# A change to a kernel

A Trainium2 kernel in raw Bass. Each change is traced through the code before it is run; then its result is given, and at the end why.

## The inputs

The reference program's inputs, by name, type and shape:

~~~text
x: float32 [16, 128, 256]
ctx_1024: float32 [16, 128, 256]
mask_1x1xSxS2_ik0: int32 [1, 1, 128, 128]
mask_BxS2_bk0: bool [16, 128]
L0_xattn_wq_w: float32 [256, 256]
L0_xattn_wq_b: float32 [256]
L0_xattn_wk_w: float32 [256, 256]
L0_xattn_wk_b: float32 [256]
L0_xattn_wv_w: float32 [256, 256]
L0_xattn_wv_b: float32 [256]
L0_xattn_out_w: float32 [256, 256]
L0_xattn_out_b: float32 [256]
L0_ffn_w_gate: float32 [8, 256]
L0_ffn_w1: float32 [8, 256, 128]
L0_ffn_w2: float32 [8, 128, 256]
L0_ffn_w3: float32 [8, 256, 128]
L0_ffn_sw1: float32 [256, 256]
L0_ffn_sw2: float32 [256, 256]
L0_ffn_sw3: float32 [256, 256]
L0_ffn_expert_bias: float32 [8]
L1_ffn_router_kernel_DE: float32 [256, 8]
L1_ffn_kernel_gating_EDF: float32 [8, 256, 512]
L1_ffn_kernel_up_EDF: float32 [8, 256, 512]
L1_ffn_kernel_down_EFD: float32 [8, 512, 256]
L2_xattn_Wq: float32 [256, 256]
L2_xattn_bq: float32 [256]
L2_xattn_Wk: float32 [256, 256]
L2_xattn_bk: float32 [256]
L2_xattn_Wv: float32 [256, 256]
L2_xattn_bv: float32 [256]
L2_xattn_Wo: float32 [256, 256]
L2_xattn_bo: float32 [256]
L2_ffn_kernel: float32 [256, 256]
L2_ffn_bias: float32 [256]
L2_ffn_a: float32 [256, 16]
L2_ffn_b: float32 [16, 256]
L3_xattn_Wk1: float32 [256, 256]
L3_xattn_Wq1: float32 [256, 256]
L3_xattn_Wv1: float32 [256, 256]
L3_xattn_Wk2: float32 [256, 256]
L3_xattn_Wq2: float32 [256, 256]
L3_xattn_Wv2: float32 [256, 256]
L3_xattn_W1: float32 [256, 256]
L3_xattn_b1: float32 [256]
L3_xattn_W2: float32 [256, 256]
L3_xattn_b2: float32 [256]
L3_xattn_gamma: float32 [256]
L3_xattn_beta: float32 [256]
L3_ffn_gate_w: float32 [8, 256]
L3_ffn_w1: float32 [8, 1024, 256]
L3_ffn_w2: float32 [8, 256, 1024]
L3_ffn_w3: float32 [8, 1024, 256]
~~~

## The kernel

This version passes the check below. Parts that the changes do not touch are left out, as marked.

~~~python
from contextlib import ExitStack
import concourse.bass as bass
from concourse import mybir
P = 128
TILES = 16
T = 4
GROUPS = TILES // T
STREAMS = 2
TS = T // STREAMS
FIRST = TILES - T
D = 256
KC = D // P
H = 16
HD = D // H
E = 8
NTOK = TILES * P
CAP = NTOK
SLOT = 128
REGION = CAP // SLOT
MOE_TILES = 2 * NTOK // SLOT + E - 1
SPARE = E * REGION
ROW = D + 4
# ... lines 23 to 31 left out
I32 = mybir.dt.int32
U32 = mybir.dt.uint32
# ... lines 34 to 36 left out
AX = mybir.AxisListType.X
RMAX = bass.bass_isa.ReduceOp.max
ds = bass.ds
PRIMED = 2
# ... lines 41 to 50 left out
        self.ring = 0
        self.acc = 0
    def phase(self, keys, turns, ring=None, side=(), unit_ring=UNIT_RING):
        if ring is not None:
            self.ring, self.acc = ring, 0
        per, table = [0] * 8, {}
# ... lines 57 to 70 left out
        plan = {key: (b, base, per[b], k) for key, (b, base, k) in table.items()}
# ... lines 72 to 74 left out
def job(plan, key, turn):
    b, base, per, k = plan[key]
    return b, turn * per + (base + k + 1)
class Waits:
    def __init__(self, engine):
        self.engine = engine
        self.plan = self.turn = None
    def at_least(self, sem, plan, key, turn, more):
        b, n = job(plan, key, turn)
        _, base, _, k = plan[key]
# ... lines 85 to 87 left out
        if self.had.get(b, -1) < base + k + more:
            self.had[b] = base + k + more
            self.engine.wait_ge(sem[b], n + more)
# ... lines 91 to 93 left out
TURN_AT, LOGITS_AT, EXP_AT, PAIR_AT, RANKS_AT = 1, 3, 5, 9, 9
# ... lines 95 to 101 stand in the diff
    pre = bp.phase([("wab", 0), ("wab", 1), ("bo",)], 1)
# ... lines 103 to 105 left out
        order = []
# ... lines 107 to 172 left out
    LOOPS = MOE_TILES // 2
# ... lines 174 to 177 left out
        for kind, turns in kinds:
# ... lines 179 to 181 left out
    moe = {}
    moe[1] = moe_plan(HIDS[1])
# ... lines 184 to 207 left out
    moe[3] = moe_plan(HIDS[3])
    ctx = ExitStack()
    with ctx:
        def sb(name, shape, dt=F32):
            return ctx.enter_context(nc.sbuf_tensor(name, shape, dt))
        sems = {}
        def sem(name):
            if name not in sems:
                sems[name] = ctx.enter_context(nc.semaphore(name))
            return sems[name]
# ... lines 218 to 226 stand in the diff
# ... lines 227 to 240 left out
# ... lines 241 to 251 stand in the diff
        kEO = BIG[:, 0:2048].rearrange("p (c a n) -> p c a n", c=KC, a=2)
# ... lines 253 to 255 left out
        ZERO = sb("zero", [P, ROW])
# ... lines 257 to 263 stand in the diff
        LGA = sb("router0_logits", [P, TILES * E])
# ... lines 265 to 269 left out
        AO = sb("att_rows", [P, T, D])
        aT = sb("att_cols", [P, KC, T * P])
# ... lines 272 to 276 left out
        EXTRA = sb("extra", [P, 3072])
# ... lines 278 to 289 left out
        small = sb("small", [P, 16, T * E])
# ... lines 291 to 294 left out
        FLAT = sb("flat_place", [P, TILES * 2])
        RANK = sb("rank", [P, T, E])
        OH = sb("onehot", [P, T, 2, E])
        OHT = sb("onehot_t", [P, T, 2, E])
        SEL = sb("selected", [P, T, E], BF16)
        base = sb("list_len", [P, E])
        lens_i = sb("lens_i", [P, E], I32)
# ... lines 302 to 317 stand in the diff
        tile_r = sb("tile_region", [1, MOE_TILES], I32)
# ... lines 319 to 337 left out
        NX = V0[:, :, :, :].rearrange("p t h n -> p (t h n)")[:, 640:640 + T * ROW].rearrange("p (t n) -> p t n", t=T)
# ... lines 339 to 342 left out
        WB = [BIG[:, 6144 * u:6144 * (u + 1)] for u in range(2)]
# ... lines 344 to 356 left out
        HR = BIG[:, 5248:6272].rearrange("p (a n) -> p a n", a=2 * T)
# ... lines 358 to 365 stand in the diff
        YS = AO[:, 0:2, :]
# ... lines 367 to 374 left out
        R3 = BIG[:, 8192:9216].rearrange("p (t n) -> p t n", t=T)
# ... lines 376 to 382 stand in the diff
            return buf[:, :, u * TS * P:(u + 1) * TS * P]
        def per_chunk(ps):
            return ps[:, :].rearrange("p (c n) -> p c n", c=KC)
        def per_tile(ps, n=D):
# ... lines 387 to 401 left out
        xg = lambda g, t: X[:, ds((T * g + t) * D, D)]
# ... lines 403 to 405 left out
        def rep(ap, n, at=1):
            s = list(ap.shape)
            return ap.unsqueeze(at).to_broadcast(s[:at] + [n] + s[at:])
# ... lines 409 to 416 left out
# ... lines 417 to 424 stand in the diff
# ... lines 425 to 432 left out
        def _(sp):
# ... lines 434 to 447 left out
            for g in range(1, GROUPS):
# ... lines 449 to 455 stand in the diff
                    sp.wait_ge(bank_full[b], n + 1)
                    sp.dma_start(CG[:, :, :], ctx_in[g * T:(g + 1) * T, :, :].rearrange("t p n -> p t n")).then_inc(sem("ctx_loaded"), 16)
                def rows_gone(count):
# ... lines 459 to 466 stand in the diff
# ... lines 467 to 471 left out
# ... lines 472 to 479 stand in the diff
                h = HIDS[layer] // P // 2
                split = KC * 4 * h * P
                def load_up(u, j):
                    e = sp.value_load(tile_e[0:1, ds(j, 1)], min_val=0, max_val=E - 1)
                    sp.dma_start(WB[u][:, 0:split], wsrc[ds(e, 1), :, 0:split].rearrange("a p n -> p (a n)")).then_inc(sem(f"up_loaded{u}"), 16)
                def load_down(u, j):
                    e = sp.value_load(tile_e[0:1, ds(j, 1)], min_val=0, max_val=E - 1)
# ... lines 487 to 515 stand in the diff
                    if more:
# ... lines 517 to 520 left out
# ... lines 521 to 527 stand in the diff
                        load_rows(0, 2 * i + 4)
                        filled(plan, turn, ("up", 1, h - 1))
# ... lines 530 to 536 stand in the diff
# ... lines 537 to 543 left out
                if layer == 1:
                    sp.sem_inc(sem("norm_rows_free"), 1)
                pair(start, 0, 0, False, True)
# ... lines 547 to 554 stand in the diff
            for dst, src in w3loads:
# ... lines 556 to 563 stand in the diff
                sp.dma_start(CG[:, :, :], ctx_in[g * T:(g + 1) * T, :, :].rearrange("t p n -> p t n")).then_inc(sem("ctx_loaded"), 16)
            def rows_free(g):
                sp.wait_ge(sem("rows_sent"), 16 * 2 * T * (g + GROUPS))
                sp.sem_inc(sem("norm_rows_free"), 1)
            def rows_out(g):
# ... lines 569 to 579 stand in the diff
# ... lines 580 to 587 left out
        def _(pe):
# ... lines 589 to 653 left out
                pe.wait_ge(sem("normed"), 2 * g + 1)
# ... lines 655 to 713 left out
                pe.wait_ge(sem("normed"), 2 * g + 2)
# ... lines 715 to 776 left out
            def experts(layer, i, kind, turn, before, before_turn):
# ... lines 778 to 786 left out
                for s in steps:
# ... lines 788 to 794 stand in the diff
# ... lines 795 to 820 left out
            def turned_rows(plan, turn, u, rows):
                ps, b = fill(plan, turn, ("xsT", u))
                for c in range(KC):
                    last = pe.transpose(ps[:, c * P:(c + 1) * P], rows[:, u, c * P:(c + 1) * P], ident[:, :])
                last.then_inc(bank_full[b], 1)
# ... lines 826 to 1038 left out
            list_ranks(j2, 0, GROUPS - 1)
# ... lines 1040 to 1046 stand in the diff
                experts(layer, LOOPS, "end", 0, loop, LOOPS - 2)
# ... lines 1048 to 1059 left out
        def _(act):
# ... lines 1061 to 1153 left out
            def experts(layer, i, kind, turn):
                steps, plan = moe[layer][kind]
                h = HIDS[layer] // P // 2
                for s in steps:
                    if s[0] == "up":
                        ps, b = full(plan, turn, s)
                        act.activation(SG[:, b, :], ps[:, 0:256], ACT.Silu).then_inc(sem("silu_slots"), 1)
# ... lines 1161 to 1173 stand in the diff
                    act.activation(dst, per_chunk(ps), ACT.Copy, scale=scale).then_inc(bank_empty[b], 1)
# ... lines 1175 to 1297 left out
        def _(dve):
            step = [0, 0, 0]
            turn_of = [0]
            def d(ins):
                ins.then_inc(sem("dve_step"), 1)
                step[2] += 1
                return ins
            def settle(but=0):
                dve.wait_ge(sem("dve_step"), turn_of[0] * step[1] + (step[0] + step[2] - but))
            def alone():
                dve.sem_inc(sem("dve_passed"), 1)
            def enter(turn, per):
                turn_of[0], step[1], step[2] = turn, per, 0
# ... lines 1311 to 1320 left out
            def tt(o, a, b, op):
                return dve.tensor_tensor(o, a, b, op)
# ... lines 1323 to 1332 left out
            def norm_apply(src, dst, count, last=None, which=range(T), stream=""):
                dve.wait_ge(sem("rstd" + stream), count)
                for t in which:
                    i = dve.tensor_scalar(dst(t), src(t), MV[:, t, 0:1], RS[:, t:t + 1], ALU.subtract, ALU.mult)
                    if t < which[-1] or last is None:
                        d(i)
                    else:
                        i.then_inc(sem(last + stream), 1)
# ... lines 1341 to 1366 left out
            def phase1(g, listed):
# ... lines 1368 to 1397 left out
# ... lines 1398 to 1404 stand in the diff
                    tt(xg(g, t), xg(g, t), ps[:, 0:D], ALU.add).then_inc(bank_empty[b], 1)
# ... lines 1406 to 1588 left out
            def layer1_rows_out(g, powers):
                def out_stats():
                    settle()
                    alone()
# ... lines 1593 to 1599 stand in the diff
# ... lines 1600 to 1614 left out
            def list_weights(plan, plan_turn, g, turn, of_probs):
# ... lines 1616 to 1653 left out
                def chosen():
# ... lines 1655 to 1659 left out
                def difference():
                    settle()
# ... lines 1662 to 1668 stand in the diff
                def first():
                    settle()
                    d(dve.reciprocal(small[:, 6, 0:T], small[:, 5, 0:T]))
# ... lines 1672 to 1692 stand in the diff
                def lengthen():
                    settle()
                    ps, b = full(plan, plan_turn, ("rk",))
                    tt(base[:, :], base[:, :], ps[:, T * E:(T + 1) * E], ALU.add).then_inc(bank_empty[b], 1)
                    d(tt(sm(11), sm(10), rep(region0[:, :], T), ALU.add))
                def of_choice():
                    settle()
                    d(tt(OHT[:, :, :, :], OH[:, :, :, :], rep(sm(11), 2, 2), ALU.mult))
                def slots():
                    settle()
# ... lines 1703 to 1719 stand in the diff
                d(dve.tensor_scalar(r(0), base[:, :], float(SLOT - 1), None, ALU.add))
# ... lines 1721 to 1748 left out
                d(dve.scalar_tensor_tensor(wide[:, 5, 0:J], w(0)[:, :, E - 1], float(SPARE), wide[:, 4, 0:J], ALU.mult, ALU.add))
# ... lines 1750 to 1764 stand in the diff
                steps, plan = moe[layer][kind]
# ... lines 1766 to 1780 stand in the diff
                        n += 1
                        ps, b = full(plan, turn, s)
                        dve.wait_ge(sem("silu_slots"), i * (2 * h) + (first + n))
                        tt(HT[:, u, 2 * c:2 * c + 2, :], ps[:, 256:512].rearrange("p (c n) -> p c n", c=2),
                           SG[:, b, :].rearrange("p (c n) -> p c n", c=2), ALU.mult).then_inc(bank_empty[b], 1)
# ... lines 1786 to 1838 stand in the diff
# ... lines 1839 to 1843 left out
                def stt(o, a, scalar, b, op0, op1):
                    return dve.scalar_tensor_tensor(o, a, scalar, b, op0, op1)
# ... lines 1846 to 1877 left out
                def add_to_x(u, name, n):
                    dve.wait_ge(sem(f"x_biased_s{u}"), 2 * g + n)
                    ps, b = full(plan, turn, (name, u))
# ... lines 1881 to 1892 stand in the diff
                    dve.wait_ge(sem("rstd_q"), g + 1)
                    for u in streams:
                        for t in of(u):
                            i = dve.tensor_scalar(XN[:, t, :], xg(g, t), MVQ[:, t, 0:1], RSQ[:, t:t + 1], ALU.subtract, ALU.mult)
                            if t < of(u)[-1]:
# ... lines 1898 to 1905 stand in the diff
# ... lines 1906 to 1908 left out
                places = Pieces([] if prev is None else list_places(plan, turn, prev, prev + GROUPS, False)).some
# ... lines 1910 to 1967 left out
                def add_out(u):
# ... lines 1969 to 1973 left out
# ... lines 1974 to 1983 stand in the diff
# ... lines 1984 to 2059 left out
            def straight(body):
                step[1] = 0
                body()
                step[0], step[2] = step[0] + step[2], 0
# ... lines 2064 to 2069 left out
            def last_rows():
# ... lines 2071 to 2074 left out
                places = Pieces(list_places(jr0, 0, former, former, True)).some
                routed_start(late.some, weights)
# ... lines 2077 to 2083 stand in the diff
                        late.some(1)
# ... lines 2085 to 2091 left out
                first = Pieces(layer1_pieces(last, 2 * last + 2, GROUPS + 1, range(1)) + layer1_rows_out(last, 2 * last + 3))
                first.until("end")
# ... lines 2094 to 2100 stand in the diff
            straight(quantized_weight)
# ... lines 2102 to 2104 left out
            straight(lambda: phase3(j3, 0, 1, 2, 0, (j3a, 0)))
# ... lines 2106 to 2112 stand in the diff
            def alone():
                pool.sem_inc(sem("pool_passed"), 1)
            def power(count, stream=""):
                pool.wait_ge(sem("variance" + stream), count)
                pool.tensor_tensor(RS[:, :], VE[:, :], neg_half[:, :], ALU.pow).then_inc(sem("rstd" + stream), 1)
            def powers(count):
# ... lines 2119 to 2123 left out
                pool.wait_ge(sem("normed"), 2 * g + 1)
# ... lines 2125 to 2127 left out
            def x_bias_streams(g, name, count, which):
                for u in range(STREAMS):
                    pool.wait_ge(sem(f"{name}_s{u}"), count)
                    alone()
                    xx = xstream(g, u).rearrange("p (t n) -> p t n", t=TS)
                    pool.tensor_tensor(xx, xx, rep(row_bias[:, which, :], TS), ALU.add).then_inc(sem(f"x_biased_s{u}"), 1)
# ... lines 2134 to 2154 stand in the diff
                    power(2 * prev + 1, "_l1")
                power(2 * g + 2)
                if sent == 0:
                    pool.wait_ge(sem("lists_zeroed"), 16 * zrows.shape[0])
# ... lines 2159 to 2171 left out
            def phase3(g, following, prev):
# ... lines 2173 to 2181 stand in the diff
                    pool.wait_ge(sem(f"n1_raw_s{u}"), g + 1)
                    pool.tensor_tensor(n1, n1, rep(row_bias[:, GAM, :], TS), ALU.mult).then_inc(sem("n1_scaled"), 1)
                    pool.wait_ge(sem("n1_scaled"), 2 * g + (u + 1))
                    pool.tensor_tensor(n1, n1, rep(row_bias[:, BET, :], TS), ALU.add).then_inc(sem(f"n1_ready_s{u}"), 1)
                powers(6 * g + 4)
# ... lines 2187 to 2196 stand in the diff
                if following is not None:
# ... lines 2198 to 2201 left out
            def k(ins):
                ins.then_inc(c, 1)
                cn[0] += 1
            def kwait():
                pool.wait_ge(c, cn[0])
            for b in range(8):
                pool.sem_inc(bank_full[b], 1)
                pool.sem_inc(bank_empty[b], 1)
# ... lines 2210 to 2216 stand in the diff
            k(pool.memset(tri[:, :], 1.0))
# ... lines 2218 to 2226 left out
            for e in range(E):
                k(pool.memset(region0[:, e:e + 1], float(e * CAP)))
# ... lines 2229 to 2235 stand in the diff
            k(pool.iota(dist_i, [[-1, P]], base=0, channel_multiplier=1))
# ... lines 2237 to 2244 left out
            sel(causal16[:, :, :], [[1, H], [-1, H]], 0, 0, -1e30)
# ... lines 2246 to 2251 stand in the diff
            kwait()
            pool.affine_select(out=head_of[:, :], in_=head_of[:, :], pattern=[[HD, 8]], compare_op=ALU.is_ge, fill=0.0,
                               base=HD - 1, channel_multiplier=-1).then_inc(sem("masks_built"), 1)
# ... lines 2255 to 2258 left out
# ... lines 2259 to 2275 stand in the diff
                alone()
                pool.indirect_dma_start(out=out_rows, out_offset=bass.IndirectOffsetOnAxis(ap=SLOTI[:, u:u + 1], axis=0),
                                        in_=YS[:, u, :], in_offset=None, compute_op=ALU.add).then_inc(sem(f"y_added{u}"), 16)
                pool.wait_ge(sem(f"y_added{u}"), 16 * (n + 1))
                pool.sem_inc(sem(f"rows_added{u}"), 1)
            start, loop, end = (moe[3][kind][1] for kind in ("start", "loop", "end"))
# ... lines 2282 to 2314 left out
    up = np.concatenate([A[F + "w3"], A[F + "sw3"].T.reshape(D, 2, HID0).transpose(1, 0, 2)])
# ... lines 2316 to 2319 left out
    def experts(gate, up, down):
        hid = gate.shape[2]
        gu = np.concatenate([gate, up], axis=2).reshape(E, KC, P, 2 * hid).transpose(0, 2, 1, 3).reshape(E, P, -1)
        dn = down.reshape(E, hid // P, P, D).transpose(0, 2, 1, 3).reshape(E, P, -1)
        return np.concatenate([gu, dn], axis=2)
# ... lines 2325 to 2334 left out
~~~

## The check

Each version is built for the chip and then run in the instruction-level simulator with its race detector on. The run must end, and the outputs must be finite and agree with the reference within bounds. A version can fail by a data race, a semaphore race, a deadlock, NaN or inf, wrong values, a read of memory that it has not written, or a refusal by the build. The simulator fills memory that was never written with NaN and refuses most reads of bytes that still belong to an earlier tile.

## Change 1, to the kernel above

~~~diff
--- before.py
+++ after.py
@@ -95,7 +95,7 @@
 LATE = range(1, T)
 LAST_SHIFT = 1
 END = "end"
-STEPS = {"moe3": 14, "last": 16}
+STEPS = {"moe1": 14, "moe3": 12, "last": 16}
 def build(nc, ins, out):
     x_in, ctx_in, mask_qk, mask_bk = ins["x"], ins["ctx"], ins["mask_qk"], ins["mask_bk"]
     bp = BankPlan()
@@ -218,9 +218,8 @@
         bank = [ctx.enter_context(nc.psum_tensor(f"bank{b}", [P, 512], F32)) for b in range(8)]
         bank_full = [sem(f"bank_full{b}") for b in range(8)]
         bank_empty = [sem(f"bank_empty{b}") for b in range(8)]
-        xs_dram = nc.dram_tensor("expert_rows_in", ((SPARE + 1) * SLOT, D), F32, kind="Internal").ap()
-        xs3_dram = nc.dram_tensor("expert_rows_in3", ((SPARE + 1) * SLOT, ROW), F32, kind="Internal").ap()
-        ys_dram = nc.dram_tensor("expert_rows_out", ((SPARE + 1) * SLOT, D), F32, kind="Internal").ap()
+        xs_dram = nc.dram_tensor("expert_rows_in", ((SPARE + 1) * SLOT, ROW), F32, kind="Internal").ap()
+        y1_dram = nc.dram_tensor("rows_by_choice", (2 * NTOK + P, D), F32, kind="Internal").ap()
         X = sb("x_stream", [P, TILES * D])
         ident = sb("ident", [P, P])
         identb = sb("ident_bf16", [P, P], BF16)
@@ -241,11 +240,7 @@
         keymask8 = sb("keymask8", [P, TILES * P // 4], I32)
         Wr0 = sb("w_router0", [P, KC, E])
         Wr = {1: sb("w_router1", [P, KC, E]), 3: sb("w_router3", [P, KC, E])}
-        IDX = sb("slot_index", [P, TILES * 2], U32)
         IDXG = sb("slot_index_group", [P, T * 2], U32)
-        IDXP = sb("slot_index_gather", [P, 2, T * 2], U32)
-        CW = sb("combine_weight", [P, TILES * 2])
-        CWP = sb("combine_weight_group", [P, T * 2])
         WREG = sb("weights", [P, 9984])
         BIG = sb("work", [P, 12288])
         KB, SB = 3, 4
@@ -257,7 +252,7 @@
         CG = sb("ctx_rows", [P, T, D])
         CG2 = sb("ctx_rows_layer1", [P, T, D])
         CG2D = sb("ctx_rows_by_dim", [P, T, D])
-        NA = sb("norm_rows_layer1", [P, T, D])
+        NA = sb("norm_rows_layer1", [P, T, ROW])
         PRDA = sb("products_dve", [P, 4 * H * HD])
         PAR = sb("head_parity", [P, 2])
         CKM = sb("k_bias_by_parity", [P, KC, 2])
@@ -302,16 +297,17 @@
         t8 = sb("tile8", [P, 6, E])
         jrow_i = BIG[:, 4096:4096 + MOE_TILES * E].bitcast(I32)
         token_i = BIG[:, 4096 + MOE_TILES * E:4096 + MOE_TILES * E + TILES].bitcast(I32)
-        dump_i = BIG[:, 4096 + MOE_TILES * E + TILES:4096 + MOE_TILES * E + TILES + 1].bitcast(I32)
-        place_i = BIG[:, 4096 + MOE_TILES * E + TILES + 1:4096 + MOE_TILES * E + TILES + 2].bitcast(I32)
+        dump_i = BIG[:, 4096 + MOE_TILES * E + TILES:4096 + MOE_TILES * E + TILES + 2].bitcast(I32)
+        place_i = BIG[:, 4096 + MOE_TILES * E + TILES + 2:4096 + MOE_TILES * E + TILES + 3].bitcast(I32)
         TOKEN = sb("token_number", [P, TILES])
-        DUMP = sb("spare_row", [P, 1])
+        DUMP = sb("spare_row", [P, 2])
+        NTOKS = sb("token_count", [P, 1])
         PLACE = sb("place_in_tile", [P, 1])
         TILE_EV = sb("tile_expert_and_rows", [P, MOE_TILES, 2])
         INFO = sb("slot_info", [P, 2, 6])
         SLOTW = sb("slot_weight", [P, 2])
         SLOTI = sb("slot_token", [P, 2], U32)
-        SLOTT = sb("slot_work", [P, 2, 3])
+        SLOTT = sb("slot_work", [P, 2, 4])
         LAB = sb("lora_product", [P, KC, D])
         jrow = sb("jrow", [P, MOE_TILES * E])
         tile_e = sb("tile_expert", [1, MOE_TILES], I32)
@@ -358,8 +354,7 @@
         HS = BIG[:, 6272:6336]
         EO = BIG[:, 6336:6592]
         wide = SPAN[:, :, :].rearrange("p h k -> p (h k)")[:, 0:6 * MOE_TILES * E].rearrange("p (a n) -> p a n", a=6)
-        XS = aT[:, 0, :].rearrange("p (u n) -> p u n", u=2)
-        XS3 = aT[:, :, :].rearrange("p c n -> p (c n)")[:, 0:2 * ROW].rearrange("p (u n) -> p u n", u=2)
+        XS = aT[:, :, :].rearrange("p c n -> p (c n)")[:, 0:2 * ROW].rearrange("p (u n) -> p u n", u=2)
         xsT = xT[:, :, :].rearrange("p c (u n) -> p u c n", u=4)
         SG = SPAN[:, 0:12, :].rearrange("p (b a) k -> p b (a k)", b=len(RING))
         HT = EXTRA[:, 0:2048].rearrange("p (u c n) -> p u c n", u=2, c=8)
@@ -376,7 +371,7 @@
         hT3 = BIG[:, 9216:10240].rearrange("p (c n) -> p c n", c=KC)
         hTt = BIG[:, 10240:11264].rearrange("p (c n) -> p c n", c=KC)
         N2B = BIG[:, 11264:12288].rearrange("p (t n) -> p t n", t=T)
-        YA = [buf[:, 0:2 * T * D].rearrange("p (a n) -> p a n", n=D) for buf in (EXTRA, BIG)]
+        YA = EXTRA[:, 0:2 * T * D].rearrange("p (k n) -> p k n", k=2)
         def tiles(buf, u):
             return buf[:, u * TS:(u + 1) * TS, :]
         def cols_of(buf, u):
@@ -417,8 +412,6 @@
         w3loads = [(W3[n], ins["w3" + n]) for n in L3N] + [(KER, ins["kernel"]), (WVV[:, :, 0:D], ins["w3v3"])]
         ZCHUNK = 43
         zrows = xs_dram.rearrange("(a p r) d -> a p (r d)", p=P, r=ZCHUNK)
-        zrows3 = xs3_dram.rearrange("(a p r) d -> a p (r d)", p=P, r=ZCHUNK)
-        yrows = ys_dram.rearrange("(a p r) d -> a p (r d)", p=P, r=ZCHUNK)
         def score_products(tt, dst, t, k):
             nk = PAIRBLK[k]
             q = NQ[:, t, :].rearrange("p (h d) -> p h d", h=H)
@@ -449,7 +442,7 @@
                 load_x(g, "x_loaded")
             sp.wait_ge(sem("zero_set"), 1)
             for i in range(zrows.shape[0]):
-                sp.dma_start(zrows[i, :, :].rearrange("p (r d) -> p r d", d=D), rep(ZERO[:, 0:D], ZCHUNK)).then_inc(sem("lists_zeroed"), 16)
+                sp.dma_start(zrows[i, :, :].rearrange("p (r d) -> p r d", d=ROW), rep(ZERO[:, :], ZCHUNK)).then_inc(sem("lists_zeroed"), 16)
             def ctx_loads():
                 def next_ctx1(g):
                     b, n = job(jv[g - 1], ("cT", 1), 0)
@@ -459,8 +452,6 @@
                     sp.wait_ge(sem("rows_sent"), 16 * 2 * T * count)
                     sp.sem_inc(sem("norm_rows_free"), 1)
                 next_ctx1(1)
-                for i in range(zrows3.shape[0]):
-                    sp.dma_start(zrows3[i, :, :].rearrange("p (r d) -> p r d", d=ROW), rep(ZERO[:, :], ZCHUNK)).then_inc(sem("lists3_zeroed"), 16)
                 next_ctx1(2)
                 for g in range(1, GROUPS):
                     sp.wait_ge(sem("shifted16"), g)
@@ -472,8 +463,6 @@
                     sp.wait_ge(sem("normed_l1"), g)
                     load_ctx2(CG2D, ins["ctx_by_dim"], g, "ctx2_by_dim_loaded")
                 rows_gone(GROUPS - 1)
-                for i in range(yrows.shape[0]):
-                    sp.dma_start(yrows[i, :, :].rearrange("p (r d) -> p r d", d=D), rep(ZERO[:, 0:D], ZCHUNK)).then_inc(sem("results_zeroed"), 16)
             def experts(layer):
                 wsrc = ins[f"moe{layer}"]
                 width = wsrc.shape[2]
@@ -487,29 +476,14 @@
                     sp.dma_start(WB[u][:, split:width], wsrc[ds(e, 1), :, split:width].rearrange("a p n -> p (a n)")).then_inc(sem(f"down_loaded{u}"), 16)
                 def load_rows(u, j):
                     r = sp.value_load(tile_r[0:1, ds(j, 1)], min_val=0, max_val=SPARE)
-                    if layer == 1:
-                        sp.dma_start(XS[:, u, :], xs_dram[ds(r * SLOT, SLOT), :]).then_inc(sem(f"rows_loaded{u}"), 16)
-                    else:
-                        sp.dma_start(XS3[:, u, :], xs3_dram[ds(r * SLOT, SLOT), :]).then_inc(sem(f"rows_loaded{u}"), 16)
+                    sp.dma_start(XS[:, u, :], xs_dram[ds(r * SLOT, SLOT), :]).then_inc(sem(f"rows_loaded{u}"), 16)
                 def filled(plan, turn, key):
                     b, n = job(plan, key, turn)
                     sp.wait_ge(bank_full[b], n + 1)
                     sp.sem_inc(sem("sp_passed"), 1)
                 def info_kept(u, count):
-                    if layer == 3:
-                        sp.wait_ge(sem(f"info_kept{u}"), count)
-                        sp.sem_inc(sem("sp_passed"), 1)
-                def store(plan, turn, u, j, i):
-                    if layer == 3:
-                        return
-                    stored = i + u
-                    sp.wait_ge(sem(f"y_stored{1 - u}"), 16 * (stored + PRIMED))
+                    sp.wait_ge(sem(f"info_kept{u}"), count + (0 if layer == 1 else LOOPS + 1 - u))
                     sp.sem_inc(sem("sp_passed"), 1)
-                    b, n = job(plan, ("acc", "y", u), turn)
-                    sp.wait_ge(bank_empty[b], n + 1)
-                    sp.sem_inc(sem("sp_passed"), 1)
-                    r = sp.value_load(tile_r[0:1, ds(j, 1)], min_val=0, max_val=SPARE)
-                    sp.dma_start(ys_dram[ds(r * SLOT, SLOT), :], YS[:, u, :]).then_inc(sem(f"y_stored{u}"), 16)
                 first, start, loop, end = (moe[layer][kind][1] for kind in ("first", "start", "loop", "end"))
                 def pair(plan, turn, i, before, more):
                     filled(plan, turn, ("xsT", 1))
@@ -521,7 +495,6 @@
                     if before:
                         filled(plan, turn, ("acc", "y", 1))
                         load_down(1, 2 * i + 1)
-                        store(plan, turn, 1, 2 * i - 1, i - 1)
                     if more:
                         filled(plan, turn, ("xsT", 0))
                         info_kept(0, i + 2)
@@ -530,7 +503,6 @@
                         load_up(1, 2 * i + 3)
                     filled(plan, turn, ("acc", "y", 0))
                     load_down(0, 2 * i + 2)
-                    store(plan, turn, 0, 2 * i, i)
                 load_up(0, 0)
                 load_down(0, 0)
                 sp.wait_ge(sem("rows_sent"), 16 * 2 * TILES * (1 if layer == 1 else 2))
@@ -547,8 +519,6 @@
                 with sp.Fori(0, LOOPS - 2) as n:
                     pair(loop, n, n + 1, True, True)
                 pair(loop, LOOPS - 2, LOOPS - 1, True, False)
-                store(end, 0, 1, 2 * LOOPS - 1, LOOPS - 1)
-                store(end, 0, 0, 2 * LOOPS, LOOPS)
             ctx_loads()
             b, n = job(jr1, ("dn",), 0)
             sp.wait_ge(bank_full[b], n + 1)
@@ -556,8 +526,17 @@
                 sp.dma_start(dst, src).then_inc(sem("w3_loaded"), 16)
             sp.dma_start(CG[:, :, :], ctx_in[0:T, :, :].rearrange("t p n -> p t n")).then_inc(sem("ctx_loaded"), 16)
             sp.wait_ge(sem("tiles_planned"), 1)
-            sp.wait_ge(sem("results_zeroed"), 16 * yrows.shape[0])
             experts(1)
+            def choice_rows(g):
+                if g == 0:
+                    for u in range(2):
+                        sp.wait_ge(sem("rows_spread"), 16 * (LOOPS + (2 - u)))
+                else:
+                    sp.wait_ge(sem("combined"), g)
+                for k in range(2):
+                    at = k * NTOK + g * T * P
+                    sp.dma_start(YA[:, k, :].rearrange("p (t n) -> p t n", t=T), y1_dram[at:at + T * P, :].rearrange("(t p) n -> p t n", t=T)).then_inc(sem("choices_loaded"), 16)
+            choice_rows(0)
             def next_ctx(plan, turn, g):
                 b, n = job(plan, ("cT", 1), turn)
                 sp.wait_ge(bank_full[b], n + 1)
@@ -569,11 +548,14 @@
                 sp.wait_ge(sem("x_done"), g + 1)
                 sp.dma_start(out[g * T:(g + 1) * T, :, :].rearrange("t p n -> p t n"), xgroup(g)).then_inc(sem("out_stored"), 16)
             next_ctx(j3f, 0, 1)
+            choice_rows(1)
             sp.dma_start(out[TILES, :, :], ZERO[:, 0:D]).then_inc(sem("out_stored"), 16)
             next_ctx(j3a, 0, 2)
+            choice_rows(2)
             rows_out(0)
             rows_free(1)
             next_ctx(j3, 0, 3)
+            choice_rows(3)
             rows_out(1)
             rows_free(2)
             rows_out(2)
@@ -788,7 +770,7 @@
                     u = s[1]
                     if s[0] == "xsT":
                         pe.wait_ge(sem(f"rows_loaded{u}"), 16 * (i + (earlier[u] + (2 if u == 0 else 1))))
-                        turned_rows(plan, turn, u, XS if layer == 1 else XS3)
+                        turned_rows(plan, turn, u, XS)
                     elif s[0] == "up":
                         if s[2] == 0:
                             pe.wait_ge(sem(f"up_loaded{u}"), 16 * (i + (earlier[u] + 1)))
@@ -1040,7 +1022,7 @@
             def all_experts(layer):
                 first, start, loop = (moe[layer][kind][1] for kind in ("first", "start", "loop"))
                 pe.wait_ge(sem("rows_loaded0"), 16 * (1 if layer == 1 else LOOPS + 2))
-                turned_rows(first, 0, 0, XS if layer == 1 else XS3)
+                turned_rows(first, 0, 0, XS)
                 experts(layer, 0, "start", 0, first, 0)
                 with pe.Fori(0, LOOPS - 1) as n:
                     experts(layer, n + 1, "loop", n, loop, n - 1)
@@ -1161,13 +1143,12 @@
                     elif s[0] == "down" and s[2] == h - 1:
                         u = s[1]
                         ps, b = full(plan, turn, ("acc", "y", u))
+                        act.wait_ge(sem(f"slots_weighted{u}"), i + (1 - u + (0 if layer == 1 else LOOPS + 1 - u)))
                         if layer == 1:
-                            act.wait_ge(sem(f"y_stored{u}"), 16 * (i - u + PRIMED))
-                            act.activation(YS[:, u, :], ps[:, 0:D], ACT.Copy).then_inc(bank_empty[b], 1)
+                            act.wait_ge(sem("rows_spread"), 16 * (i + (1 - u)))
                         else:
-                            act.wait_ge(sem(f"slots_weighted{u}"), i + (1 - u))
                             act.wait_ge(sem(f"rows_added{u}"), i + (PRIMED - u))
-                            act.activation(YS[:, u, :], ps[:, 0:D], ACT.Copy, scale=SLOTW[:, u:u + 1]).then_inc(bank_empty[b], 1)
+                        act.activation(YS[:, u, :], ps[:, 0:D], ACT.Copy, scale=SLOTW[:, u:u + 1]).then_inc(bank_empty[b], 1)
             def fold_weights():
                 def product(name, dst, scale=1.0):
                     ps, b = full(folds, 0, (name,))
@@ -1398,7 +1379,7 @@
                 places(3)
                 norm_out(T - 1)
                 until("shifted")
-                places(6)
+                places(8)
                 dve.wait_ge(sem("x_biased"), g + 1)
                 for t in range(T):
                     ps, b = full(plan, turn, ("xo", t))
@@ -1593,7 +1574,7 @@
                     norm_stats(lambda t: xg(g, t), 1e-5, stream="_l1")
                 def out_rows():
                     dve.wait_ge(sem("norm_rows_free"), g + PRIMED)
-                    norm_apply(lambda t: xg(g, t), lambda t: NA[:, t, :], powers, "normed", stream="_l1")
+                    norm_apply(lambda t: xg(g, t), lambda t: NA[:, t, 0:D], powers, "normed", stream="_l1")
                 return [out_stats, out_rows, "end"]
             class Pieces:
                 def __init__(self, pieces):
@@ -1662,7 +1643,7 @@
                     tt(small[:, 8, 0:T], two[:, :, 1], two[:, :, 0], ALU.subtract).then_inc(sem("router_in"), 1)
                 return [largest, shift, above, equal, equal_before, ahead, ranks, select, choices, probs, chosen, chosen_two, difference]
             def list_places(plan, plan_turn, g, turn, of_probs):
-                cw = CW[:, ds(g * 2 * T, 2 * T)].rearrange("p (t k) -> p t k", k=2)
+                rows = NA if of_probs else NX
                 def denominator():
                     dve.wait_ge(sem("router_exp"), 2 * turn + 2)
                     d(dve.tensor_scalar(small[:, 5, 0:T], small[:, 8, 0:T], 1.0, None, ALU.add))
@@ -1672,21 +1653,16 @@
                 def second():
                     settle()
                     d(tt(small[:, 7, 0:T], small[:, 6, 0:T], small[:, 8, 0:T], ALU.mult))
-                    if of_probs:
-                        d(dve.tensor_copy(cw[:, :, 0], small[:, 6, 0:T]))
-                def keep():
-                    settle()
-                    d(dve.tensor_copy(cw[:, :, 1], small[:, 7, 0:T]))
                 def facts():
                     settle()
-                    d(dve.tensor_copy(NX[:, :, D], TOKEN[:, g * T:(g + 1) * T]))
-                    d(tt(NX[:, :, D + 2], small[:, 6, 0:T], small[:, 7, 0:T], ALU.subtract))
-                    d(dve.tensor_copy(NX[:, :, D + 3], small[:, 7, 0:T]))
+                    d(dve.tensor_copy(rows[:, :, D], TOKEN[:, g * T:(g + 1) * T]))
+                    d(tt(rows[:, :, D + 2], small[:, 6, 0:T], small[:, 7, 0:T], ALU.subtract))
+                    d(dve.tensor_copy(rows[:, :, D + 3], small[:, 7, 0:T]))
                 def first_choice():
                     d(tt(OHT[:, :, 0, :], OH[:, :, 0, :], rep(region0[:, :], T), ALU.mult))
                 def first_expert():
                     settle()
-                    d(dve.tensor_reduce(NX[:, :, D + 1], OHT[:, :, 0, :], AX, ALU.add))
+                    d(dve.tensor_reduce(rows[:, :, D + 1], OHT[:, :, 0, :], AX, ALU.add))
                 def place():
                     ps, b = full(plan, plan_turn, ("rk",))
                     d(tt(sm(10), ps[:, 0:T * E].rearrange("p (t e) -> p t e", t=T), rep(base[:, :], T), ALU.add))
@@ -1703,17 +1679,14 @@
                     d(dve.tensor_reduce(sm(12, 2), OHT[:, :, :, :], AX, ALU.add))
                 def found():
                     settle()
-                    if of_probs:
-                        d(dve.tensor_copy(IDX[:, ds(g * 2 * T, 2 * T)], small[:, 12, 0:2 * T]))
                     dve.tensor_copy(IDXG[:, :], small[:, 12, 0:2 * T]).then_inc(sem("slots_found"), 1)
                     evacuated(plan, plan_turn, ("rk",))
-                kept = [keep] if of_probs else [facts, first_choice, first_expert]
-                return [denominator, first, second] + kept + [place, lengthen, of_choice, slots, found]
+                return [denominator, first, second, facts, first_choice, first_expert, place, lengthen, of_choice, slots, found]
             def lists(plan, plan_turn, g, turn, of_probs):
                 for piece in list_weights(plan, plan_turn, g, turn, of_probs) + list_places(plan, plan_turn, g, turn, of_probs):
                     piece()
                 settle()
-            def plan_tiles(rows):
+            def plan_tiles():
                 J = MOE_TILES
                 w = lambda i: wide[:, i, :].rearrange("p (j e) -> p j e", e=E)
                 r = lambda i: t8[:, i, :]
@@ -1750,15 +1723,14 @@
                 d(dve.tensor_copy(tile_e[0:1, :], wide[0:1, 3, 0:J]))
                 settle()
                 dve.tensor_copy(tile_r[0:1, :], wide[0:1, 5, 0:J]).then_inc(sem("tiles_planned"), 1)
-                if rows:
-                    d(tt(w(0), j, rep(r(3), J), ALU.subtract))
-                    d(dve.tensor_scalar(TILE_EV[:, :, 0], wide[:, 3, 0:J], float(CAP), None, ALU.mult))
-                    settle()
-                    d(dve.scalar_tensor_tensor(w(0), w(0), -float(SLOT), rep(base[:, :], J), ALU.mult, ALU.add))
-                    settle()
-                    d(tt(w(0), w(0), w(1), ALU.mult))
-                    settle()
-                    d(dve.tensor_reduce(TILE_EV[:, :, 1], w(0), AX, ALU.add))
+                d(tt(w(0), j, rep(r(3), J), ALU.subtract))
+                d(dve.tensor_scalar(TILE_EV[:, :, 0], wide[:, 3, 0:J], float(CAP), None, ALU.mult))
+                settle()
+                d(dve.scalar_tensor_tensor(w(0), w(0), -float(SLOT), rep(base[:, :], J), ALU.mult, ALU.add))
+                settle()
+                d(tt(w(0), w(0), w(1), ALU.mult))
+                settle()
+                d(dve.tensor_reduce(TILE_EV[:, :, 1], w(0), AX, ALU.add))
                 d(dve.memset(base[:, :], 0.0))
                 settle()
             def experts(layer, i, kind, turn):
@@ -1766,15 +1738,14 @@
                 h = HIDS[layer] // P // 2
                 first = 0 if layer == 1 else MOE_TILES * (HIDS[1] // P // 2)
                 n = 0
-                if layer == 3 and kind == "end":
-                    slot_weights(1, i - 1)
-                    slot_weights(0, i)
+                if kind == "end":
+                    slot_weights(layer, 1, i - 1)
+                    slot_weights(layer, 0, i)
                 for s in steps:
                     if s[0] == "xsT":
-                        if layer == 3:
-                            if kind != "start" or s[1] == 0:
-                                slot_weights(s[1], i - s[1])
-                            keep_info(s[1], 2 * i + (2 - s[1]))
+                        if kind != "start" or s[1] == 0:
+                            slot_weights(layer, s[1], i - s[1])
+                        keep_info(layer, s[1], i + (1 - s[1]))
                         rows_out(plan, turn, s[1])
                     elif s[0] == "up":
                         _, u, c = s
@@ -1786,53 +1757,58 @@
             def rows_out(plan, turn, u):
                 ps, b = full(plan, turn, ("xsT", u))
                 dve.tensor_copy(xsT[:, u, :, :], ps[:, 0:D].rearrange("p (c n) -> p c n", c=KC)).then_inc(bank_empty[b], 1)
-            def slot_weights(u, n):
+            def slot_weights(layer, u, n):
                 token, chosen, more, second, expert, rows = (INFO[:, u, i:i + 1] for i in range(6))
-                first, held, far = (SLOTT[:, u, i:i + 1] for i in range(3))
-                settle()
-                dve.wait_ge(sem(f"rows_added{u}"), n + PRIMED)
+                first, held, far, later = (SLOTT[:, u, i:i + 1] for i in range(4))
+                spare = DUMP[:, 0:1] if layer == 1 else DUMP[:, 1:2]
+                stt = dve.scalar_tensor_tensor
+                settle()
+                if layer == 1:
+                    dve.wait_ge(sem("rows_spread"), 16 * (n + 1))
+                else:
+                    dve.wait_ge(sem(f"rows_added{u}"), n + PRIMED)
                 alone()
-                d(dve.scalar_tensor_tensor(first, chosen, expert, more, ALU.is_equal, ALU.mult))
+                d(stt(first, chosen, expert, more, ALU.is_equal, ALU.mult))
                 d(tt(held, PLACE[:, :], rows, ALU.is_lt))
-                d(tt(far, token, DUMP[:, :], ALU.subtract))
+                if layer == 1:
+                    d(stt(later, chosen, expert, NTOKS[:, :], ALU.not_equal, ALU.mult))
+                    settle()
+                    d(stt(far, token, spare, later, ALU.subtract, ALU.add))
+                else:
+                    d(tt(far, token, spare, ALU.subtract))
                 settle()
                 d(tt(SLOTW[:, u:u + 1], first, second, ALU.add))
-                d(tt(far, far, held, ALU.mult))
-                settle()
-                d(tt(far, far, DUMP[:, :], ALU.add))
+                d(stt(far, far, held, spare, ALU.mult, ALU.add))
                 settle()
                 dve.tensor_copy(SLOTI[:, u:u + 1], far).then_inc(sem(f"slots_weighted{u}"), 1)
-            def keep_info(u, j):
-                dve.wait_ge(sem(f"rows_loaded{u}"), 16 * (LOOPS + 1 - u) + (8 * (j + (2 - u)) if isinstance(j, int) else 8 * (j + (2 - u))))
+            def keep_info(layer, u, n):
+                dve.wait_ge(sem(f"rows_loaded{u}"), 16 * (n + (1 + (0 if layer == 1 else LOOPS + 1 - u))))
                 alone()
-                d(dve.tensor_copy(INFO[:, u, 4:6], TILE_EV[:, ds(j, 1), :].rearrange("p a n -> p (a n)")))
-                dve.tensor_copy(INFO[:, u, 0:4], XS3[:, u, D:ROW]).then_inc(sem(f"info_kept{u}"), 1)
+                d(dve.tensor_copy(INFO[:, u, 4:6], TILE_EV[:, ds(2 * n + u, 1), :].rearrange("p a n -> p (a n)")))
+                dve.tensor_copy(INFO[:, u, 0:4], XS[:, u, D:ROW]).then_inc(sem(f"info_kept{u}"), 1)
             def all_experts(layer):
                 first = moe[layer]["first"][1]
-                if layer == 1:
-                    rows_out(first, 0, 0)
-                    experts(layer, 0, "start", 0)
-                    with dve.Fori(0, LOOPS - 1) as n:
-                        experts(layer, n + 1, "loop", n)
-                    experts(layer, LOOPS, "end", 0)
-                    return
                 def opening():
-                    keep_info(0, 0)
+                    keep_info(layer, 0, 0)
                     rows_out(first, 0, 0)
                     experts(layer, 0, "start", 0)
                 straight(opening)
                 with dve.Fori(0, LOOPS - 1) as n:
-                    enter(n, STEPS["moe3"])
+                    enter(n, STEPS[f"moe{layer}"])
                     experts(layer, n + 1, "loop", n)
                 leave(LOOPS - 1)
                 straight(lambda: experts(layer, LOOPS, "end", 0))
-            def combine(g, turn, u=0):
-                d(dve.tensor_copy(CWP[:, :], CW[:, ds(g * 2 * T, 2 * T)]))
-                dve.wait_ge(sem(f"rows_gathered{u}"), 16 * 2 * T * (turn + 1))
-                settle()
-                for t in range(T):
-                    d(dve.scalar_tensor_tensor(xg(g, t), YA[u][:, 2 * t, :], CWP[:, 2 * t:2 * t + 1], xg(g, t), ALU.mult, ALU.add))
-                settle()
+            def combine(g, k):
+                x = X[:, ds(g * T * D, T * D)]
+                dve.wait_ge(sem("choices_loaded"), 32 * (g + 1))
+                settle()
+                i = tt(x, x, YA[:, k, :], ALU.add)
+                if k == 0:
+                    d(i)
+                else:
+                    i.then_inc(sem("combined"), 1)
+                    dve.wait_ge(sem("combined"), g + 1)
+                    alone()
             def phase3(plan, turn, g, following, prev=None, before=None):
                 streams = range(STREAMS)
                 xrows, xn = (lambda t: xg(g, t)), (lambda t: XN[:, t, :])
@@ -1881,12 +1857,6 @@
                     tt(xstream(g, u), xstream(g, u), ps[:, :], ALU.add).then_inc(bank_empty[b], 1)
                     evacuated(plan, turn, (name, u))
                     alone()
-                def combine_second(g):
-                    for t in range(T):
-                        i = dve.scalar_tensor_tensor(xg(g, t), YA[0][:, 2 * t + 1, :], CWP[:, 2 * t + 1:2 * t + 2], xg(g, t), ALU.mult, ALU.add)
-                        i.then_inc(sem("combined"), 1)
-                    dve.wait_ge(sem("combined"), T * (g + 1))
-                    alone()
                 def query_stats(g):
                     norm_stats(lambda t: xg(g, t), 1e-5, range(T), "_q", STQ, MVQ, VEQ)
                 def query_rows(g):
@@ -1898,8 +1868,8 @@
                                 d(i)
                         i.then_inc(sem(f"query_s{u}"), 1)
                 if before is None:
-                    combine(g, g)
-                    combine_second(g)
+                    combine(g, 0)
+                    combine(g, 1)
                     query_stats(g)
                     query_rows(g)
                     for u in streams:
@@ -1974,10 +1944,10 @@
                     alone()
                     stats(u, xrows, 1e-5)
                 if following is not None:
-                    combine(following, following)
+                    combine(following, 0)
                 leaky(0)
                 if following is not None:
-                    combine_second(following)
+                    combine(following, 1)
                 leaky(1)
                 if following is not None:
                     query_stats(following)
@@ -2077,7 +2047,7 @@
                 for g in range(GROUPS):
                     routed_pairs(g)
                     if g == 0:
-                        places(9)
+                        places(11)
                     late.some(5)
                     for t in range(T):
                         routed_gate(g, t)
@@ -2094,7 +2064,7 @@
                 logits_out(j2, 0)
                 lists(j2, 0, GROUPS - 1, GROUPS - 1, True)
             straight(last_rows)
-            straight(lambda: plan_tiles(False))
+            straight(plan_tiles)
             straight(prepare3)
             all_experts(1)
             dve.wait_ge(sem("w3_loaded"), 16 * len(w3loads))
@@ -2106,7 +2076,7 @@
             straight(lambda: phase3(j3, 1, 2, 3, 1, (j3, 0)))
             straight(lambda: phase3(j3e, 0, GROUPS - 1, None, GROUPS - 2, (j3, 1)))
             straight(lambda: last_lists(2 * GROUPS - 1))
-            straight(lambda: plan_tiles(True))
+            straight(plan_tiles)
             all_experts(3)
         @block.gpsimd
         def _(pool):
@@ -2134,21 +2104,13 @@
             def query_power(g):
                 pool.wait_ge(sem("variance_q"), g + 1)
                 pool.tensor_tensor(RSQ[:, :], VEQ[:, :], neg_half[:, :], ALU.pow).then_inc(sem("rstd_q"), 1)
-            def scatter(turn, rows, rows_to=xs_dram):
+            def scatter(turn, rows):
                 pool.wait_ge(sem("slots_found"), turn + 1)
                 alone()
                 for t in range(T):
                     for k in range(2):
-                        pool.indirect_dma_start(out=rows_to, out_offset=bass.IndirectOffsetOnAxis(ap=IDXG[:, 2 * t + k:2 * t + k + 1], axis=0),
+                        pool.indirect_dma_start(out=xs_dram, out_offset=bass.IndirectOffsetOnAxis(ap=IDXG[:, 2 * t + k:2 * t + k + 1], axis=0),
                                                 in_=rows[:, t, :], in_offset=None).then_inc(sem("rows_sent"), 16)
-            def gather(g, turn, u=0):
-                pool.tensor_copy(IDXP[:, u, :], IDX[:, ds(g * 2 * T, 2 * T)]).then_inc(sem("gather_index"), 1)
-                pool.wait_ge(sem("gather_index"), turn + 1)
-                alone()
-                for t in range(T):
-                    for k in range(2):
-                        pool.indirect_dma_start(out=YA[u][:, 2 * t + k, :], out_offset=None, in_=ys_dram,
-                                                in_offset=bass.IndirectOffsetOnAxis(ap=IDXP[:, u, 2 * t + k:2 * t + k + 1], axis=0)).then_inc(sem(f"rows_gathered{u}"), 16)
             def phase1(g, sent):
                 prev = g - 1
                 if g > 0:
@@ -2173,9 +2135,6 @@
                 powers(6 * g + 1)
                 x_bias_streams(g, "normed", 3 * g + 1, BF2)
                 powers(6 * g + 2)
-                if following is not None:
-                    pool.wait_ge(sem("combined"), T * (g + 1))
-                    gather(following, g + 1)
                 powers(6 * g + 3)
                 for u in range(STREAMS):
                     n1 = tiles(N1, u)
@@ -2187,10 +2146,8 @@
                 for u in range(STREAMS):
                     pool.wait_ge(sem(f"normed_s{u}"), 3 * g + 3)
                     pool.tensor_tensor(tiles(N2B, u), tiles(N2, u), rep(row_bias[:, BB2, :], TS), ALU.add).then_inc(sem(f"n2_biased_s{u}"), 1)
-                if prev == 0:
-                    pool.wait_ge(sem("lists3_zeroed"), 16 * zrows3.shape[0])
                 if prev is not None:
-                    scatter(prev + GROUPS, NX, xs3_dram)
+                    scatter(prev + GROUPS, NX)
                 if following is not None:
                     query_power(following)
                 powers(6 * g + 5)
@@ -2210,7 +2167,6 @@
             for n in PRIMED_SEMS:
                 pool.sem_inc(sem(n), PRIMED)
             for u in range(2):
-                pool.sem_inc(sem(f"y_stored{u}"), 16 * PRIMED)
                 pool.sem_inc(sem(f"rows_added{u}"), PRIMED)
             pool.memset(ZERO[:, :], 0.0).then_inc(sem("zero_set"), 1)
             k(pool.memset(ident[:, :], 0.0))
@@ -2229,7 +2185,9 @@
                 k(pool.memset(t8[:, 5, e:e + 1], float(e * REGION)))
             k(pool.iota(jrow_i, [[1, MOE_TILES], [0, E]], base=0, channel_multiplier=0))
             k(pool.iota(token_i, [[P, TILES]], base=0, channel_multiplier=1))
-            k(pool.iota(dump_i, [[1, 1]], base=NTOK, channel_multiplier=1))
+            k(pool.iota(dump_i[:, 0:1], [[1, 1]], base=2 * NTOK, channel_multiplier=1))
+            k(pool.iota(dump_i[:, 1:2], [[1, 1]], base=NTOK, channel_multiplier=1))
+            k(pool.memset(NTOKS[:, :], float(NTOK)))
             k(pool.iota(place_i, [[1, 1]], base=0, channel_multiplier=1))
             k(pool.iota(flat_i[:, 0:2 * FIRST], [[2 * P, FIRST], [1, 2]], base=2 * P * T, channel_multiplier=2))
             k(pool.iota(flat_i[:, 2 * FIRST:2 * TILES], [[2 * P, T], [1, 2]], base=0, channel_multiplier=2))
@@ -2246,6 +2204,8 @@
             k(pool.tensor_copy(jrow[:, :], jrow_i))
             k(pool.tensor_copy(TOKEN[:, :], token_i))
             k(pool.tensor_copy(DUMP[:, :], dump_i))
+            for u in range(2):
+                k(pool.tensor_copy(SLOTI[:, u:u + 1], dump_i[:, 0:1]))
             k(pool.tensor_copy(PLACE[:, :], place_i))
             k(pool.tensor_copy(DIST, dist_i))
             k(pool.tensor_copy(FLAT[:, :], flat_i))
@@ -2259,17 +2219,31 @@
             for g in range(GROUPS):
                 phase1(g, g - 2 if g >= 2 else None)
             layer1(GROUPS - 1)
+            def spread_rows(plan, turn, u):
+                b, k = job(plan, ("acc", "y", u), turn)
+                pool.wait_ge(bank_empty[b], k + 1)
+                alone()
+                spread(u)
+            def spread(u):
+                pool.indirect_dma_start(out=y1_dram, out_offset=bass.IndirectOffsetOnAxis(ap=SLOTI[:, u:u + 1], axis=0),
+                                        in_=YS[:, u, :], in_offset=None).then_inc(sem("rows_spread"), 16)
+            start, loop, end = (moe[1][kind][1] for kind in ("start", "loop", "end"))
+            for u in range(2):
+                spread(u)
+            spread_rows(start, 0, 0)
+            with pool.Fori(0, LOOPS - 1) as n:
+                spread_rows(loop, n, 1)
+                spread_rows(loop, n, 0)
+            spread_rows(end, 0, 1)
+            spread_rows(end, 0, 0)
             pool.wait_ge(sem("absmax"), 1)
             pool.partition_all_reduce(MX[:, 2:3], MX[:, 1:2], P, RMAX).then_inc(sem("absmax_all"), 1)
-            for u in range(2):
-                pool.wait_ge(sem(f"y_stored{u}"), 16 * (PRIMED + LOOPS + 1 - u))
-            gather(0, 0)
             pool.wait_ge(sem("x_bias_folded"), 1)
             query_power(0)
             x_bias_streams(0, "query", 1, BO2)
             for g in range(GROUPS):
                 phase3(g, g + 1 if g < GROUPS - 1 else None, g - 1 if g else None)
-            scatter(2 * GROUPS - 1, NX, xs3_dram)
+            scatter(2 * GROUPS - 1, NX)
             def add_rows(plan, turn, u, n):
                 b, k = job(plan, ("acc", "y", u), turn)
                 pool.wait_ge(bank_empty[b], k + 1)
~~~

### Trace

1. Hunks in order.
- STEPS gains "moe1": 14, and "moe3" goes 14 to 12.
- `xs_dram` takes ROW columns; `xs3_dram` and `ys_dram` go; `y1_dram` (2*NTOK+P rows) appears.
- IDX, IDXP, CW and CWP go; NA grows to ROW; `dump_i` and DUMP get two columns; NTOKS is new; SLOTT has 4 columns.
- XS is one ROW-wide view of aT; YA is one view of EXTRA.
- The zeroing of `zrows3` and `yrows`, `lists3_zeroed`, `results_zeroed`, `store` and `y_stored` go.
- SP gains `choice_rows`, on `rows_spread`, `combined` and `choices_loaded`.
- PE reads XS in both layers. ACT always scales by SLOTW and waits on `rows_spread` in layer 1.
- DVE: list pieces 9 to 11, `plan_tiles` unconditional, `slot_weights`/`keep_info` for both layers, and `combine` by whole-group adds.
- Pool: the gathers go; `spread` and `spread_rows` scatter YS to `y1_dram`; SLOTI is preset from `dump_i[:, 0:1]`.

2. Do the step counts agree? Layer 1 `slot_weights` has d() on first, held, later, far, SLOTW and the far update: 6. `keep_info` adds 1, so 7 per u and 14 per trip. Layer 3 lacks `later`: 5+1 = 6, so 12. Both match STEPS.

3. Piece counts. The list is denominator, first, second, facts, first_choice, first_expert, place, lengthen, of_choice, slots, found: 11. `places(3)` and `places(8)` make 11, and `places(11)` matches. This closes.

4. Shapes. (SPARE+1)*SLOT = 129*128 = 16512 = 3*128*43, so `zrows` still has 3 chunks, now of ROW columns, and ZERO is [P, ROW]. `NA[:, t, 0:D]` keeps the normed columns, and `facts` writes columns D to D+3, so `rows[:, t, :]` is fully written. XS needs 2*260 = 520 of aT's 1024 columns. The added small tiles are tens of bytes, while IDX, CW and others are removed, so space is no concern.

5. Dump rows. For layer 1, far = (token - spare + later)*held + spare, with spare = 2*NTOK + p. A held slot goes to token, or to NTOK + token as second choice; any other goes to row 2*NTOK + p, at most 2*NTOK+127, inside `y1_dram`. Every token/choice row is written once, so the missing zero fill is harmless provided all spreads have landed before SP reads them.

6. Counts of `info_kept{u}` and `slots_weighted{u}`. In layer 1, u=0 gets LOOPS+1 and u=1 gets LOOPS increments, since "start" skips u=1 and "end" adds one each. The layer 3 offset LOOPS+1-u agrees. ACT for u=0 at i=0 waits for 1; for u=1 at i=1 it waits for 1, the first weighting of u=1. `keep_info` waits 16*(n+1) on `rows_loaded{u}`, one per buffer. This closes.

7. Now `rows_spread`. Increment: `in_=YS[:, u, :], in_offset=None).then_inc(sem("rows_spread"), 16)`. The name has no u, unlike `rows_added{u}`, `y_added{u}` and `slots_weighted{u}`. LOOPS = MOE_TILES//2 = 39//2 = 19. Order of issue on Pool: init u=0 (total 16), init u=1 (32), tile 0 (48), tile 1 (64), tile 2 (80), and so on. Tile j brings the total to 16*(j+3); tile 38 brings it to 656.

8. Do the waits count both buffers? `dve.wait_ge(sem("rows_spread"), 16 * (n + 1))` at u=0, n=0 asks for 16, then writes `SLOTI[:, 0]`. The two initial spreads are issued back to back (`for u in range(2): spread(u)`) with nothing waited between them. Both add to this one count. The Trainium skill states that a DMA's 16 comes as single increments from engines that finish independently, and that two DMAs in flight on one semaphore can fill each other's count. So the value 16 can come from either spread, or from a mixture. That is a wait met by different increments.

9. ACT has the same shape: `act.wait_ge(sem("rows_spread"), 16 * (i + (1 - u)))` asks for 16 at i=0, u=0, before overwriting `YS[:, 0, :]`, which initial spread 0 reads. At u=1, i=1 it asks for 16 again, before `YS[:, 1, :]`, although spread 1 is the second in the count.

10. Middle trip, i=10, u=0. Tile 20 reuses the buffers of tile 18, whose spread brings the total to 336. The DVE wait is 16*11 = 176 and the ACT wait 176, totals reached around tile 8. Nothing on that path holds the SLOTI and YS writes until tile 18's spread has finished reading. `alone()` orders no DMA. The Pool side only waits `bank_empty` for the fill. So a data race follows as well.

11. Last use. `choice_rows(0)` waits 16*21 = 336 and 16*20 = 320, while all spreads amount to 656. SP may then load `y1_dram` rows not yet spread, and overwrite EXTRA, which holds HT, while late tiles still use it. The sums LOOPS+2 and LOOPS+1 are exactly per-buffer counts (one initial plus 20 or 19 tiles), so all waits are written for two semaphores while one exists.

12. Could an unseen order make the first wait sound? A cover for it would be some wait for 32 on `rows_spread` before the first DVE wait of 16. Every printed wait and both increments are in the changed lines, and the initial spreads have no completion wait on Pool. No such cover is printed, so the question stays open against the kernel.

13. Could it hang instead? Every threshold is lower than the total that arrives, so no wait is left unmet. `combined` counts g+1 per group, and `choice_rows(g)` waits for g. `choices_loaded` grows by 32 per group and is waited at 32*(g+1), with the next loads held until `combined`. This part holds.

14. Other effects. The two initial spreads write the same dump rows with no order between them, but those rows are never read by `choice_rows`, which stops at row 2*NTOK. Removing the gathers removes `rows_gathered`, whose only printed readers are gone too.

15. Weighing. The fault on one shared `rows_spread` is met from the first layer-1 expert tile on: the DVE wait for 16 stands against two unordered 16-increments in flight. The SLOTI, YS and `y1_dram` races come from the same miscount and follow it. The forecast is a semaphore race at the early `rows_spread` waits, with a data race on YS, SLOTI or `y1_dram` as the nearest alternative.

Verdict before the run: it fails with a semaphore race (chance of passing: 4 in 100).

### Result

The version failed with a data race.

~~~text
RaceCondition: Single-core race (core 0)
WRITE(rows_by_choice) without proper synchronization with prior op WRITE(rows_by_choice) that updates rows_spread to 16, but this WRITE only waited on rows_spread >= 0. Both are SDMA packets (numbered per (queue, engine) ring, over the whole run, in the order their producers registered them): prior is packet #32 on SWDGE queue 0 (qPoolDynamic) engine 0; current is packet #33 on SWDGE queue 0 (qPoolDynamic) engine 0: same ring (engine 0), but no packet from #32 up to (not including) #33 carries DMB or WB, and a bit on the later packet itself orders nothing before it. Remedy: DMB or WB on the ea [cut]
Prior Instruction I-9556 :  PL DMACopy out=[dt.float32@rows_by_choice_set:[[256, 4224], [1, 256]]] in=[dt.float32@att_rows_set:[[1024, 128], [1, 256]], dt.uint32@slot_token_set:[[2, 128], [1, 1]], R[Pool_last_index_9554]] queue=qPoolDynamic mode=Copy oob_is_err=True cce_op=AluOpType.bypass single_packet=False ant_dge_precooked=False  update:S[rows_spread]+=16
Current Instruction I-9559 :  PL DMACopy out=[dt.float32@rows_by_choice_set:[[256, 4224], [1, 256]]] in=[dt.float32@att_rows_set+256:[[1024, 128], [1, 256]], dt.uint32@slot_token_set+1:[[2, 128], [1, 1]], R[Pool_last_index_9557]] queue=qPoolDynamic mode=Copy oob_is_err=True cce_op=AluOpType.bypass single_packet=False ant_dge_precooked=False  update:S[rows_spread]+=16
~~~

## Trying a fix

Packets #32 and #33 on one ring both write `rows_by_choice`; #32 raises `rows_spread` to 16, and #33 waited only for 0. They are the two opening `spread(u)` calls: both `SLOTI` columns were preset from `dump_i[:, 0:1]`, so both target rows 2*NTOK+p. Step 14 noted this overlap but took it as harmless. Queue order does not order two writes. Later tiles with unheld slots share those rows too. The changed line `in_=YS[:, u, :], in_offset=None).then_inc(sem("rows_spread"), 16)` also merges counts that the DVE, ACT and SP waits take per buffer. This repair supplies completion before the next spread and one count per buffer. Waiting inside `spread` covers every call; separate opening dump rows would leave the later overlaps. The message is cut within its remedy.

~~~diff
--- before.py
+++ after.py
@@ -531,5 +531,5 @@
                 if g == 0:
                     for u in range(2):
-                        sp.wait_ge(sem("rows_spread"), 16 * (LOOPS + (2 - u)))
+                        sp.wait_ge(sem(f"rows_spread{u}"), 16 * (LOOPS + (2 - u)))
                 else:
                     sp.wait_ge(sem("combined"), g)
@@ -1146,5 +1146,5 @@
                         act.wait_ge(sem(f"slots_weighted{u}"), i + (1 - u + (0 if layer == 1 else LOOPS + 1 - u)))
                         if layer == 1:
-                            act.wait_ge(sem("rows_spread"), 16 * (i + (1 - u)))
+                            act.wait_ge(sem(f"rows_spread{u}"), 16 * (i + (1 - u)))
                         else:
                             act.wait_ge(sem(f"rows_added{u}"), i + (PRIMED - u))
@@ -1765,5 +1765,5 @@
                 settle()
                 if layer == 1:
-                    dve.wait_ge(sem("rows_spread"), 16 * (n + 1))
+                    dve.wait_ge(sem(f"rows_spread{u}"), 16 * (n + 1))
                 else:
                     dve.wait_ge(sem(f"rows_added{u}"), n + PRIMED)
@@ -2220,21 +2220,23 @@
                 phase1(g, g - 2 if g >= 2 else None)
             layer1(GROUPS - 1)
-            def spread_rows(plan, turn, u):
+            def spread_rows(plan, turn, u, n):
                 b, k = job(plan, ("acc", "y", u), turn)
                 pool.wait_ge(bank_empty[b], k + 1)
                 alone()
-                spread(u)
-            def spread(u):
+                spread(u, n)
+            def spread(u, n):
                 pool.indirect_dma_start(out=y1_dram, out_offset=bass.IndirectOffsetOnAxis(ap=SLOTI[:, u:u + 1], axis=0),
-                                        in_=YS[:, u, :], in_offset=None).then_inc(sem("rows_spread"), 16)
+                                        in_=YS[:, u, :], in_offset=None).then_inc(sem(f"rows_spread{u}"), 16)
+                pool.wait_ge(sem(f"rows_spread{u}"), 16 * (n + 1))
+                alone()
             start, loop, end = (moe[1][kind][1] for kind in ("start", "loop", "end"))
             for u in range(2):
-                spread(u)
-            spread_rows(start, 0, 0)
+                spread(u, 0)
+            spread_rows(start, 0, 0, 1)
             with pool.Fori(0, LOOPS - 1) as n:
-                spread_rows(loop, n, 1)
-                spread_rows(loop, n, 0)
-            spread_rows(end, 0, 1)
-            spread_rows(end, 0, 0)
+                spread_rows(loop, n, 1, n + 1)
+                spread_rows(loop, n, 0, n + 2)
+            spread_rows(end, 0, 1, LOOPS)
+            spread_rows(end, 0, 0, LOOPS + 1)
             pool.wait_ge(sem("absmax"), 1)
             pool.partition_all_reduce(MX[:, 2:3], MX[:, 1:2], P, RMAX).then_inc(sem("absmax_all"), 1)
~~~

Each spread now completes before Pool issues another, so no two writes to the dump rows are in flight. Buffer 0 ends at 16*(LOOPS+2) and buffer 1 at 16*(LOOPS+1), the counts SP waits for; every later increment follows the ones already counted. The new Pool waits depend only on DMAs already issued, so they add no cycle. Two more semaphores replace one. The main risk is a second fault hidden behind this one, such as the new use of the `NA` columns. Chance of passing: 77 in 100.

The patched version passed the check.

The two `rows_spread{u}` semaphores replace one, so the net addition is one, not two. The run confirms both halves together: the version with a completion wait after every spread and `rows_spread{u}` passes; neither half was run alone, nor was the patched version run on a chip. It cures the fault but adds more order than needed: spreads of the two buffers never overlap, even where their rows are disjoint. The other place to mend the double write is the dump row index (`DUMP`, `SLOTI` and the size of `y1_dram`), one range per buffer, with `rows_spread{u}` kept.

## Why change 1 failed

The deciding rule is in the message and in the Trainium skill's page on DMA: the queue or engine does not order the writes of two DMAs. The order that the page gives a kernel author is a wait on the first one's completion semaphore before the second is issued.

Before the change, layer 1 wrote its results through `store`, and `sp.wait_ge(sem(f"y_stored{1 - u}"), 16 * (stored + PRIMED))` held each store until the other buffer's store had completed. The change removed that wait and put nothing in its place.

On a chip the reported pair should do no harm, because `choice_rows` reads at most row 4095 (not run). The shared count is another matter: its early waits could let live data be overwritten there (not run).

The trace in hindsight. Step 14 reached the exact pair and set it aside: "those rows are never read by `choice_rows`". It assumed that unread bytes cannot race, but the check fails an unordered double write. The two adjacent `spread(u)` calls showed it: Pool issues the second with no wait, before any expert tile's spread, so the pair is met first. Step 5 computed the dump row without asking who else writes it.

Step 15 therefore ranked wrongly. The miscount of steps 7 to 11 is recounted and stands: totals up to 656 against waits of 336 and 320. It is a second fault, unreported in the first run, and the patched version lacks it through `rows_spread{u}`. In step 6 the reason given fits only `slots_weighted{u}`; the extra `info_kept0` comes from `opening`. Step 4 credits `facts` with columns D to D+3, but `first_expert` writes column D+1; the rows are still fully written.

To carry over. When a change scatters unwanted rows to a dump area, compare the destination rows of every two DMAs that can be in flight together: an unordered double write fails this check even where nothing reads the rows. Give each buffer in flight its own dump rows, or wait for one DMA's completion before issuing the next. Where waits count completions per buffer, give each buffer its own completion semaphore.
